# A change to a kernel

A Trainium2 kernel in Tile. Each change is traced through the code before it is run; then its result is given, and at the end why.

## The inputs

From the reference program:

~~~python
kernel_name = 'mk_adj_resnorm_d4_adj_512_45ee3c'
~~~

The reference program's inputs, by name, type and shape:

~~~text
x: float32 [2708, 512]
adj: float32 [2708, 2708]
L0_gnn_W: float32 [512, 512]
L0_gnn_b: float32 [512]
L1_gnn_W: float32 [512, 512]
L1_gnn_b: float32 [512]
L2_gnn_W_stack: float32 [2, 512, 1024]
L3_gnn_W: float32 [8, 512, 64]
L3_gnn_b: float32 [8, 64]
~~~

## The kernel

This version passes the check below. Parts that the changes do not touch are left out, as marked.

~~~python
from contextlib import ExitStack
import concourse.bass as bass
import concourse.tile as tile
from concourse import mybir
from concourse.masks import make_identity
from concourse._compat import with_exitstack
FP = mybir.dt.float32
FR = mybir.dt.float32r
BF = mybir.dt.bfloat16
I32 = mybir.dt.int32
U8 = mybir.dt.uint8
AF = mybir.ActivationFunctionType
# ... lines 13 to 16 left out
P = 128
N = 2708
D = 512
NB = 22
NP = NB * P
DC = D // P
BANK = 512
CH = [(0, 512), (512, 512), (1024, 512), (1536, 512), (2048, 384), (2432, 276)]
GROUPS = [(0, 4), (4, 8), (8, 12), (12, 16), (16, 19), (19, 22)]
# ... lines 26 to 29 left out
QUARTERS, QW = 4, P // 4
ONLY, REST = 2, 4
LISTS = QUARTERS * ONLY + REST
PAD = 16
PAIR = D + 2 * P
FAR = 4096
PAGES, WIDES = 87, 11
TWO = 3
# ... lines 38 to 67 left out
class Kernel:
    def __init__(self, ctx, tc, x_in, x_t, adj, adj_t, w0, b0, w1, b1, w2, w2_t, w3, b3, out):
# ... lines 70 to 76 left out
        self.small = ctx.enter_context(tc.tile_pool(name="small", bufs=4))
        scratch = ctx.enter_context(tc.tile_pool(name="scratch", bufs=1, space=DRAM))
# ... lines 79 to 103 left out
        self.turned = [
            [
                scratch.tile([P, DC, w], FP, tag=f"t{s}_{k}", name=f"t{s}_{k}")
                for k, (_, w) in enumerate(CH)
            ]
            for s in range(2)
# ... lines 110 to 136 left out
    def load_w(self, pool, src, width, name, bufs=1):
# ... lines 138 to 164 left out
        ps = pool.tile([P, DC, P], FP, tag="tr", name=f"tr_{name}")
# ... lines 166 to 169 left out
        ps = pool.tile([P, D], FP, tag="mm", name=f"mm_{name}")
# ... lines 171 to 175 left out
    def attention(self, before, after):
        nc, tc, small = self.nc, self.tc, self.small
        with ExitStack() as ctx:
# ... lines 179 to 182 left out
            rows, turned, wpool = pool("rows", 4), pool("turned", 3), pool("wpool", 1)
# ... lines 184 to 189 left out
            wst = gat.tile([P, DC, N], FP, tag="wst", name="wst")
# ... lines 191 to 256 left out
            def finish(i, acc, rden, last):
# ... lines 258 to 262 left out
                first = rows.tile([P, D], FP, tag="before", name=f"xb{i}", bufs=2)
# ... lines 264 to 268 left out
            for layer in range(2):
                w = self.load_w(wpool, self.w2[layer], 2 * D, f"w_2{layer}")
                for i in range(NB):
                    ps = self.transposed(ps_tr, x[i], f"x{i}")
                    xt = turned.tile([P, DC, P], FP, tag="t", name=f"xt{i}")
# ... lines 274 to 289 left out
    def general(self):
        nc, tc, small = self.nc, self.tc, self.small
        ones, ones_b, rdeg, dis = self.ones[:, 0:1], self.ones_b[:, 0:1], self.rdeg, self.dis
        def layer(number, source, weights, scale, bias, epilogue):
            with ExitStack() as ctx:
# ... lines 295 to 298 left out
                rows, turned = pool("g_rows", 4), pool("g_turned", 3)
# ... lines 300 to 308 left out
                for i in range(NB):
                    xt = turned.tile([P, DC, P], FP, tag="t", name=f"g_xt{i}")
# ... lines 311 to 316 left out
                def count(g, at):
                    some = ap.tile([P, NB, GW], BF, tag="some", name=f"some{g}", bufs=1)
# ... lines 319 to 323 left out
                    def rest():
                        for j in range(GW // P):
# ... lines 326 to 335 left out
                            nc.tensor.matmul(
                                ps[:, 1:2], part[:, bass.ts(j, P)], ones, start=True, stop=True
# ... lines 338 to 344 left out
                for g in range(NG):
                    at = ap.tile([P, NB, GW], FP, tag="at", name=f"g_at{number}_{g}")
                    nc.sync.dma_start(
                        at,
                        self.adj_t[:, bass.ts(g, GW)].rearrange("(c p) j -> p c j", p=P),
                    )
                    degrees = count(g, at) if number == 0 else None
                    for j in range(GW // P):
                        i = g * (GW // P) + j
                        acc = ps_acc.tile([P, D], FP, tag="acc", name=f"g_acc{number}_{i}")
                        for c in range(NB):
                            nc.tensor.matmul(
                                acc,
                                at[:, c, bass.ts(j, P)],
# ... lines 359 to 364 left out
                        r = rows.tile([P, D], FP, tag="row", name=f"g_r{number}_{i}")
                        o = rows.tile([P, D], FP, tag="o", name=f"g_o{number}_{i}")
# ... lines 367 to 385 left out
        given = [self.x_in[bass.ts(i, P), :] for i in range(NB)]
        layer(0, given, self.w0, None, self.b0, end0)
        layer(1, self.saved[0], self.w1, dis, self.b1, end1)
        self.attention(self.saved[1], self.saved[2])
        layer(3, self.saved[2], self.w3, None, self.b3, end3)
    def other_weights(self):
# ... lines 392 to 394 left out
        ):
            sums = self.small.tile([P, 2], FP, tag="bad_sum", name="bad_sum")
            total, some = sums[:, 0:1], sums[:, 1:2].bitcast(BF)[:, 0:1]
            nc.vector.tensor_reduce(total, self.bad, AX.X, ALU.add)
            nc.vector.tensor_scalar_min(some, total, 1.0)
            ps = ps_bad.tile([P, 1], FP, tag="bad", name="bad_ps")
            nc.tensor.matmul(ps, self.ones_b, some, start=True, stop=True)
            flag = self.small.tile([P, 1], I32, tag="flag", name="flag")
            nc.vector.tensor_scalar_min(flag, ps, 1.0)
        return nc.values_load(flag[0:1, 0:1])
def blocks_of(k):
    c0, cw = CH[k]
# ... lines 407 to 417 stand in the diff
    rest = [[QUARTERS * ONLY + t] for t in range(REST)]
    return rest + [[q * ONLY + t for q in range(QUARTERS)] for t in range(ONLY)]
def cost(columns):
    return 4 * columns / 2400
class Layer:
    def __init__(self, number, source, weights, bias):
        self.number, self.source, self.weights, self.bias = number, source, weights, bias
        self.hi, self.lo = [None] * NB, [None] * NB
        self.rows = [None] * NB
        self.acc, self.ht, self.done, self.part = {}, {}, {}, {}
# ... lines 428 to 430 left out
class Run:
    def __init__(self, *layers):
        self.layers, self.before, self.phase = layers, None, 0
        self.seq = [
            (ly, k, g) for ly in layers for k in range(len(CH)) for g in range(len(GROUPS))
        ]
class Fast:
# ... lines 438 to 441 left out
    def page(self, name, dtype=FP, shape=(P, BANK)):
        return self.pages.tile(list(shape), dtype, tag="page", name=name)
    def wide(self, name, shape=(P, D + P)):
        return self.wides.tile(list(shape), FP, tag="wide", name=name)
    def bank(self, half, name, shape=(P, BANK)):
        return self.banks[half % 2].tile(list(shape), FP, tag="bank", name=name)
    def run(self):
        kernel, nc = self.k, self.nc
        with ExitStack() as ctx:
# ... lines 451 to 455 left out
            self.banks = [pool(f"banks{h}", 4, space=PSUM) for h in range(2)]
            given = [kernel.x_in[bass.ts(i, P), :] for i in range(NB)]
            l0 = Layer(0, given, kernel.w0, kernel.b0)
            l1 = Layer(1, kernel.saved[0], kernel.w1, kernel.b1)
            l3 = Layer(3, kernel.saved[2], kernel.w3, kernel.b3)
            self.attention = attention = Attention(self)
            self.jobs, self.due, self.other, self.beats = [], None, 1, 0
# ... lines 463 to 468 stand in the diff
                if g == 1:
                    attention.project(attention.layers[0], 1)
            run = Run(l3)
            run.seq = [(l3, k, g) for k in range(TWO) for g in range(4)]
            run.seq += [(l3, k, g) for g in (4, 5) for k in range(2)]
            run.seq += [(l3, k, g) for k in range(2, TWO) for g in (4, 5)]
            run.seq += [(l3, k, g) for k in range(TWO, len(CH)) for g in range(len(GROUPS))]
            attention.run(self.early(run))
            for j in range(*GROUPS[5]):
                l3.rows[j] = attention.made[j]
# ... lines 479 to 482 left out
            for some in (parts[:-1], parts[-1:]):
                made = []
                for i, n, ps in some:
                    made.append((i, n, self.combine(ly, k, len(made), i, n, ps)))
                self.finish(ly, k, made)
    def work(self, engine):
        while self.jobs:
            job = self.jobs[0][1]
            if self.due is None:
                self.due = next(job)
            if self.due != engine:
                return
            self.due = next(job, None)
            if self.due is not None:
                return
            self.jobs.pop(0)
    def beat(self):
        self.beats += 1
        if self.beats % 3 != 1:
            self.work(("DVE", "", "PE")[self.beats % 3])
    def packed(self, k):
        while self.jobs and self.jobs[0][0] <= k:
            self.work("PE")
            self.work("DVE")
    def early(self, run):
        seq = run.seq
        yield True
        self.load(*seq[0])
        self.load(*seq[1])
        yield True
        self.prepare(*seq[0])
        yield True
        for t in range(4 * TWO):
# ... lines 516 to 518 left out
            if t < 2:
                self.attention.need(GROUPS[t + 2][1] - 1)
# ... lines 521 to 523 left out
            if t == 4 * TWO - 1:
                self.attention.need(GROUPS[4][1] - 1)
                for j in range(*GROUPS[4]):
                    ly.rows[j] = self.attention.made[j]
# ... lines 528 to 530 left out
            for n, j in enumerate(range(*GROUPS[g])):
# ... lines 532 to 552 left out
        for _ in self.normalizing(mv, rows):
# ... lines 554 to 563 left out
    def few(self, half, name, n, columns, weights, moving):
        ps = self.bank(half, name)
        for c in range(DC):
            self.nc.tensor.matmul(
                ps[c * QW : c * QW + n, :columns], weights(c), moving(c), start=True, stop=True
            )
        return ps
    def total(self, dst, ps, n, columns):
        part = lambda c: ps[c * QW : c * QW + n, :columns]
        self.nc.vector.tensor_copy(dst, part(0))
        for c in range(1, DC):
            self.nc.vector.tensor_add(dst, dst, part(c))
# ... lines 576 to 590 left out
        nc, cw = self.nc, CH[k][1]
# ... lines 592 to 602 left out
        ly.w = []
# ... lines 604 to 607 left out
        ly.bt = self.page(f"bias{ly.number}")
# ... lines 609 to 614 left out
    def halve(self, ly, j):
        nc = self.nc
        hi = self.page(f"xh{ly.number}_{j}", FR)
        lo = self.page(f"xl{ly.number}_{j}", FR)
        s = self.k.dis[:, j : j + 1] if ly.number == 1 else 1.0
        x = ly.rows[j]
        if j == NB - 1:
            x, s = self.fold(ly, x, s)
            hi, lo = hi[:, :P], lo[:, :P]
        nc.scalar.activation(hi, x, AF.Copy, scale=s)
        nc.vector.scalar_tensor_tensor(lo, x, s, hi.bitcast(FP), ALU.mult, ALU.subtract)
        ly.hi[j], ly.lo[j], ly.rows[j] = hi, lo, None
# ... lines 627 to 637 left out
    def load(self, ly, k, g):
        c0, cw = CH[k]
# ... lines 640 to 643 left out
        if ly.number == 0:
            tiles = []
            for j in js:
# ... lines 647 to 655 left out
                few = self.k.adj_t[j * P : j * P + QW, c0 : c0 + cw]
                for d in range(DC):
                    self.nc.sync.dma_start(at[d * QW : (d + 1) * QW, :cw], few)
            ly.done["at", k, g] = tiles
# ... lines 660 to 664 left out
        if ly.number == 0 and g == (2 if k else 4):
            xt = [self.page(f"xt{k}_{c}") for c in range(DC)]
# ... lines 667 to 673 left out
        (j0, j1), cw = GROUPS[g], CH[k][1]
        at = self.page(f"at{ly.number}_{k}_{g}", U8, (P, DC, cw))
# ... lines 676 to 678 left out
    def prepare(self, ly, k, g, between=None, late=False):
        nc, (c0, cw) = self.nc, CH[k]
# ... lines 681 to 684 left out
        for j, at in zip(range(*GROUPS[g]), ats):
# ... lines 686 to 706 left out
        (c0, cw), (j0, j1) = CH[k], GROUPS[g]
# ... lines 708 to 723 left out
        for _ in self.examining:
            pass
    def examine(self, ly, k, g, ats):
        nc, cw = self.nc, CH[k][1]
# ... lines 728 to 757 left out
    def multiply(self, ly, k, g, only=None, ds=range(DC)):
        nc, cw = self.nc, CH[k][1]
        blocks = only or range(*GROUPS[g])
        two = ly.number == 3 and k < TWO
        starts, stops = ((0, 16), (15, NB - 2)) if two else ((0,), (NB - 2,))
        if blocks[0] in starts and 0 in ds:
# ... lines 764 to 766 left out
        if blocks[-1] == NB - 1:
            blocks = blocks[:-1]
            for x in (ly.hi, ly.lo) if 0 in ds else ():
                for d in range(DC):
                    few = slice(d * QW, (d + 1) * QW)
# ... lines 772 to 791 left out
        nc, cw = self.nc, CH[k][1]
        ly.both = both = self.page(f"both{k}", BF)
# ... lines 794 to 796 left out
    def degree_ends(self, ly, k):
        nc, cw, both = self.nc, CH[k][1], ly.both
        i0, n = CH[k][0] // P, len(blocks_of(k))
        ps = self.bank(k + 1, f"deg{k}")
# ... lines 801 to 816 left out
        xt = ly.done["xt", k]
# ... lines 818 to 820 left out
        for _ in self.rsqrt(self.k.dis[:, i0 : i0 + n], cnt, DEG_EPS):
# ... lines 822 to 824 left out
    def evict(self, ly, k):
        nc, cw = self.nc, CH[k][1]
        ly.ht[k] = ht = []
        xt = ly.done.pop(("xt", k), None)
# ... lines 829 to 843 left out
        for i, lo, n in sorted(blocks_of(k), key=lambda b: b[2] > QW):
# ... lines 845 to 867 left out
        for i, _, _ in blocks_of(k):
# ... lines 869 to 872 left out
        for i, _, n in blocks_of(k):
# ... lines 874 to 881 left out
    def sum(self, ly, i, n, ps):
# ... lines 883 to 887 left out
        if n <= QW:
            t = self.page(f"mm_sb{ly.number}_{i}")
            self.total(t[:n], ps, n, D)
# ... lines 891 to 902 left out
    def finish(self, ly, k, parts):
        nc, out = self.nc, []
        for i, n, x in parts:
# ... lines 906 to 908 left out
            out.append((i, o, n))
        self.normalize(ly.mv[k], [(x, o, n) for (_, n, x), (_, o, _) in zip(parts, out)])
        for i, o, n in out:
            if ly.number == 3:
                nc.sync.dma_start(self.k.out[i * P : i * P + n, :], o[:n])
            else:
                rows = n if ly.number else P
                nc.gpsimd.dma_start(self.k.saved[ly.number][i][:rows], o[:rows])
        return sorted(out, key=lambda b: b[0])
    def begin(self):
        nc, t = self.nc, self.page("begin", BF)
        nc.vector.memset(t, 1.0)
        ps = self.bank(0, "begin")
        for _ in range(7):
            nc.tensor.matmul(ps, t[:, :P], t[:, :BANK], start=True, stop=True)
    def before_products(self, run, t):
        seq = run.seq
        ly, k, g = seq[t]
        if t == 0:
            mixing = self.attention.mix(0)
            next(mixing)
            self.begin()
# ... lines 931 to 938 left out
        if ly.number == 0 and k == len(CH) - 1:
            if g < 4:
                for j in range(*GROUPS[g]):
                    self.load_rows(run.layers[1], j)
# ... lines 943 to 945 left out
        if t + 1 < len(seq) and seq[t + 1][0].number == ly.number:
            late = ly.number == 1 and (k, g) < (0, len(GROUPS) - 1)
            note = self.prepare(*seq[t + 1], late=late)
            if late:
                self.notes.append(note)
        if ly.number == 0 and g == len(GROUPS) - 2:
            self.degrees(ly, k)
        if t == 0:
            for _ in mixing:
                pass
    def step(self, run, t):
        ly, k, g = run.seq[t]
        self.other = (k + 1) % 2
# ... lines 959 to 966 stand in the diff
            next(ends)
            self.multiply(ly, k, g, ds=range(2, DC))
        else:
            self.multiply(ly, k, g)
        if g == len(GROUPS) - 1 and k in ly.begun:
            self.evict(ly, k)
        wide = CH[k][1] == BANK
        if run.before and run.phase in ((1, 3, 4, 5) if wide else (1, 5)):
            self.work("PE")
        if run.before:
            self.ends(run, run.phase)
            run.phase += 1
            if run.phase in ((3, 4, 5) if wide else (4,)):
                self.work("DVE")
# ... lines 981 to 986 left out
        if g == len(GROUPS) - 1:
            if ly.number == 3:
                self.biased(ly, k)
            if ly.number == 0:
                if k == len(CH) - 1:
                    note = self.prepare(
                        *run.seq[t + 1], between=lambda: next(ends), late=True
                    )
                else:
                    next(ends)
                next(ends)
# ... lines 998 to 1003 stand in the diff
                for _ in ends:
                    pass
                self.checked()
            run.before, run.phase = (ly, k), 0
# ... lines 1008 to 1013 stand in the diff
    def ends(self, run, g):
        nc, (ly, k) = self.nc, run.before
        if g == 0:
            run.parts = self.project(ly, k)
            run.x = []
            if ly.number == 1 and k == len(CH) - 1:
                self.beat()
        if g in (0, 1):
            for i, n, ps in run.parts[:2] if g == 0 else run.parts[2:]:
                run.x.append((i, n, self.combine(ly, k, len(run.x), i, n, ps)))
        if g == 1:
            run.o = self.finish(ly, k, run.x)
            if ly.number == 0 and k == len(CH) - 1:
                for i, o, _ in run.o:
                    run.layers[1].rows[i] = o
        if ly.number == 1 and g == 2:
            rows = [(o, n) for _, o, n in run.o]
            self.turn(rows, k, k, f"x2t{k}", self.k.turned[0][k], nc.gpsimd)
    def index(self, k):
        nc, kernel = self.nc, self.k
        i0, n, nq = CH[k][0] // P, len(blocks_of(k)), QUARTERS
        plan = self.page(f"plan{k}", BF, (P, 6, n, NB))
        names = ("some", "a", "b", "kept", "row", "which")
        tile_ = lambda name: plan[:, names.index(name), :, :]
        one, four = [P, n, NB], [P, n, nq, NB]
        flat = lambda t: t.rearrange("p n q j -> p (n q) j")
        def running(f):
            m = f.shape[1]
            for e in range(5):
                to = ups[1 + e % 2][:, :m, :]
                nc.vector.tensor_add(
                    to[:, :, PAD:], f[:, :, PAD:], f[:, :, PAD - 2**e : PAD + NB - 2**e]
                )
                f = to
            return f
        def ranks(name, f, up):
            ps = self.bank(self.other, f"{name}{k}", [P, f.shape[1], NB])
# ... lines 1051 to 1053 left out
        def over_quarters(to, a, b, f):
            nc.vector.tensor_add(a, f[:, :, 0, :], f[:, :, 1, :])
            nc.vector.tensor_add(b, f[:, :, 2, :], f[:, :, 3, :])
            nc.vector.tensor_add(to, a, b)
        yield "DVE"
# ... lines 1059 to 1064 left out
        some, a, b = (tile_(t) for t in ("some", "a", "b"))
# ... lines 1066 to 1069 left out
        nc.vector.tensor_mul(only4, f, a.unsqueeze(2).to_broadcast(four))
        up = running(only)
        yield "PE"
        rank = ranks("rank", only, up)
        yield "DVE"
        keep = self.page(f"keep{k}", BF, four)
# ... lines 1076 to 1080 left out
        place4 = self.page(f"place4{k}", FP, four)
# ... lines 1082 to 1124 left out
        sums, t = both_sums[:, :, : 2 * LISTS], both_sums[:, :, 2 * LISTS :]
        for q in range(n):
            rows, both = self.one_hot(i0 + q, row[:, q, :], which[:, q, :])
            if q == 0:
                examine()
            yield "PE"
            ps = self.bank(self.other, f"list{i0 + q}", (P, 2 * LISTS))
            for j in range(NB):
                nc.tensor.matmul(
                    ps,
                    rows[j // 8][:, j % 8, :],
# ... lines 1136 to 1139 left out
            nc.scalar.copy(sums[:, q, :], ps)
            yield "DVE"
        nc.vector.scalar_tensor_tensor(
            t, sums[:, :, LISTS:], float(P), sums[:, :, :LISTS], ALU.mult, ALU.add
        )
        nc.vector.tensor_scalar_add(kernel.givers[:, i0 : i0 + n, :], t, float(NP - 1))
    def one_hot(self, s, row, which):
        nc, kernel = self.nc, self.k
        rows = []
        for j0 in range(0, NB, 8):
            w = min(8, NB - j0)
            at_row = self.page(f"at_row{s}_{j0}", BF, (P, 8, P))
            nc.vector.tensor_tensor(
                at_row[:, :w, :],
                kernel.upto.unsqueeze(1).to_broadcast([P, w, P]),
                row[:, j0 : j0 + w].unsqueeze(2).to_broadcast([P, w, P]),
                ALU.is_equal,
            )
            rows.append(at_row)
        marks = self.page(f"marks{s}", BF, (P, NB, 3 * LISTS))
        hit, both = marks[:, :, 2 * LISTS :], marks[:, :, : 2 * LISTS]
        nc.vector.tensor_tensor(
            hit,
            kernel.upto[:, :LISTS].unsqueeze(1).to_broadcast([P, NB, LISTS]),
            which.unsqueeze(2).to_broadcast([P, NB, LISTS]),
# ... lines 1165 to 1167 left out
        nc.vector.tensor_mul(
            both[:, :, LISTS:], hit, kernel.block.unsqueeze(2).to_broadcast([P, NB, LISTS])
        )
        return rows, both
class Chunk:
    def __init__(self, ly, k):
        self.ly, self.k, self.cw = ly, k, CH[k][1]
        self.name = f"{ly.number}_{k}"
        self.blocks = blocks_of(k)
        self.s, self.masks, self.ends = {}, {}, []
        self.half = self.cw // 2
        self.seven = k in SEVEN
# ... lines 1180 to 1182 left out
        self.apart = 2 if self.seven else 1
        self.fetched, self.rden = [], None
        self.x, self.first = {}, {}
        self.rows = set()
        self.mv = None
        self.to_weigh = []
        for q, (i, _, _) in enumerate(self.blocks):
            ts = lists_of(i)
            self.to_weigh += [(q, t, t is ts[0], t is ts[-1]) for t in ts]
        self.to_fetch = [(q, t) for q, ts, _, _ in self.to_weigh for t in ts]
        self.first_fetch = self.to_fetch[0]
class AttentionLayer:
    def __init__(self, number, pairs):
# ... lines 1196 to 1201 stand in the diff
        self.f, self.k, self.nc = fast, fast.k, fast.nc
        self.page, self.bank = fast.page, fast.bank
        tc = self.k.tc
        self.scratch = self.k.ctx.enter_context(
            tc.tile_pool(name="pairs", bufs=1, space=DRAM)
        )
        self.pairs = [
            [
                self.scratch.tile([NP, 2 * PAIR + D], FP, tag=f"p{a}{b}", name=f"pairs{a}{b}")
# ... lines 1211 to 1214 left out
        self.mixed = self.scratch.tile([DC, P, D], FP, tag="mixed", name="mixed")
        self.quarter = [
            [
                self.scratch.tile(
                    [2, P, pairs_of(k)[0] * P], FP, tag=f"q{a}_{k}", name=f"quarter{a}_{k}"
# ... lines 1220 to 1224 left out
        self.sums = [
            [
                self.scratch.tile([3, P, 2, 2 * P], FP, tag=f"u{a}_{k}", name=f"sums{a}_{k}")
# ... lines 1228 to 1231 left out
        self.layers = [AttentionLayer(a, self.pairs[a]) for a in range(2)]
        self.clock, self.fetch_free, self.pending = 0.0, 0.0, []
        self.left = None
        self.to_soften = []
    def blank(self):
        t, n = self.page("blank"), NP - N
        self.nc.gpsimd.memset(t, 0.0)
        for pairs in (p for ly in self.pairs for p in ly):
            self.nc.sync.dma_start(
                pairs[N:, : 2 * PAIR + D].rearrange("j (r d) -> j r d", d=D),
                t[:n, :].unsqueeze(1).to_broadcast([n, (2 * PAIR + D) // D, D]),
            )
    def begin(self, step):
        if step == 0:
            self.load_w(self.layers[0])
        else:
            self.load_xt(self.layers[0], step - 1)
            if step == 2:
                self.load_xt(self.layers[0], 2)
    def mix(self, a):
        nc = self.nc
        w = [[self.page(f"wt{a}_{h}_{c}") for c in range(DC)] for h in range(2)]
        for c in range(DC):
            for h in range(2):
                nc.sync.dma_start(w[h][c], self.k.w2_t[a, h, bass.ts(c, P), :])
        yield True
        ps = [self.bank(1 - a, f"mix{a}_{m}") for m in range(DC)]
        def end(m):
            t = self.page(f"mixed{a}_{m}")
            nc.scalar.copy(t, ps[m])
            if a == 0:
                nc.sync.dma_start(self.mixed[m], t)
            else:
                self.layers[a].mixed.append(t)
        for e in range(DC):
            for c, m in [(e, m) for m in range(DC)] if a == 0 else [(c, e) for c in range(DC)]:
                nc.tensor.matmul(
                    ps[m], w[1][c][:, bass.ts(m, P)], w[0][c], start=(c == 0), stop=(c == DC - 1)
# ... lines 1270 to 1272 left out
            self.advance(DC * cost(D))
            yield True
        for m in range(DC) if a == 0 else ():
            end(m)
    def load_w(self, ly):
        for c in range(DC):
            t = self.page(f"w2_{ly.number}_{c}")
            self.nc.sync.dma_start(t, self.k.w2[ly.number, bass.ts(c, P), :D])
            ly.w.append(t)
            if ly.number == 0:
                t = self.page(f"mixed_{c}")
                self.nc.sync.dma_start(t, self.mixed[c])
                ly.mixed.append(t)
    def load_xt(self, ly, k):
        if k >= len(CH) or k in ly.xt:
            return
        ly.xt[k] = xt = []
        for c in range(DC):
            t = self.page(f"xt2_{ly.number}_{k}_{c}")
            self.nc.sync.dma_start(
                t[:, : CH[k][1]], self.k.turned[ly.number][k][:, c, :]
            )
            xt.append(t)
# ... lines 1296 to 1302 stand in the diff
        for m in range(DC):
            ps = self.bank(0, f"wst{a}_{k}_{m}")
            for c in range(DC):
                nc.tensor.matmul(
                    ps[:, :cw],
                    ly.mixed[c][:, bass.ts(m, P)],
                    xt[c][:, :cw],
                    start=(c == 0),
                    stop=(c == DC - 1),
                )
            t = self.page(f"wst_sb{a}_{k}_{m}")
            nc.scalar.copy(t[:, :cw], ps[:, :cw])
# ... lines 1315 to 1350 stand in the diff
        cut = lambda t, c0: t[:, c0 : c0 + wide * P]
        return (
            [cut(w[c], 0) for c in range(2)],
            [cut(w[c], h) for c in range(2)],
            [cut(w[2 + c], 0) for c in range(2)],
            [cut(w[2 + c], h) for c in range(2)],
        )
    def sum_weights(self, ly, k):
        nc, a = self.nc, ly.number
        wide = pairs_of(k)[0] * P
        a11, a21, a12, a22 = self.quarters(ly, k)
        names = ("s1", "s2", "s4")
        if k < STREAMED:
            ly.streamed[k] = [self.page(f"{n}_{a}_{k}", FP, (P, 2, wide)) for n in names]
            tiles = {
                n: [t[:, c, :] for c in range(2)] for n, t in zip(names, ly.streamed[k])
            }
        else:
            t = self.page(f"s12_{a}_{k}", FP, (P, 4, P))
            free = CH[k][1]
            tiles = {
                "s1": [t[:, c, :] for c in range(2)],
                "s2": [t[:, 2 + c, :] for c in range(2)],
                "s4": [ly.wst[k][c][:, free : free + P] for c in range(2)],
            }
        for c in range(2):
            nc.vector.tensor_add(tiles["s1"][c], a21[c], a22[c])
            nc.vector.tensor_sub(tiles["s2"][c], tiles["s1"][c], a11[c])
            nc.vector.tensor_sub(tiles["s4"][c], a12[c], tiles["s2"][c])
            nc.sync.dma_start(self.quarter[ly.number][k][c], a21[c])
        ly.sums[k] = {"a11": a11, "a12": a12, "a22": a22, "s3": a21, **tiles}
        ly.plain.add(k)
    def keep_sums(self, ly, k):
        for n, t in enumerate(ly.streamed[k]):
            self.nc.sync.dma_start(self.sums[ly.number][k][n], t)
    def load_sums(self, ly, k):
        for n, name in enumerate(("s1", "s2", "s4")):
            t = self.page(f"{name}_{ly.number}_{k}", FP, (P, 2, 2 * P))
            self.nc.sync.dma_start(t, self.sums[ly.number][k][n])
            ly.sums[k][name] = [t[:, c, :] for c in range(2)]
    def replace(self, ly, k):
        if k in ly.plain:
            ly.plain.remove(k)
            t = ly.sums[k]
            for c in range(2):
                self.nc.vector.tensor_sub(t["s3"][c], t["a11"][c], t["s3"][c])
    def restore(self, ly, k):
        for c in range(2):
            self.nc.sync.dma_start(ly.sums[k]["s3"][c], self.quarter[ly.number][k][c])
        del ly.sums[k]
        ly.plain.add(k)
    def sum_moving(self, ch):
        nc, h, cw = self.nc, ch.half, ch.cw
        b = [t[:, :h] for t in ch.xt], [t[:, h:cw] for t in ch.xt]
        for n in ("t1", "t2", "t4"):
            t = self.page(f"{n}_{ch.name}", FP, (P, 2, h))
            ch.part[n] = [t[:, c, :] for c in range(2)]
        for c in range(2):
            t1, t2, t4 = (ch.part[n][c] for n in ("t1", "t2", "t4"))
            nc.vector.tensor_sub(t1, b[1][c], b[0][c])
            nc.vector.tensor_sub(t2, b[1][2 + c], t1)
            nc.vector.tensor_sub(t4, b[0][2 + c], t2)
        ch.part["b11"], ch.part["b21"], ch.part["b22"] = b[0][:2], b[0][2:], b[1][2:]
    def replace_moving(self, ch):
        h, cw = ch.half, ch.cw
# ... lines 1416 to 1432 stand in the diff
                t["sums"][w][c][:, bass.ts(b, P)],
                ch.part[x][c],
                start=(start and c == 0),
                stop=(c == 1),
                skip_group_check=not start,
            )
        self.advance(2 * cost(ch.half))
    def pair_steps(self, ch):
        nc, h, cw = self.nc, ch.half, ch.cw
        pairs = [(k, b) for k in range(len(CH)) for b in range(pairs_of(k)[0])]
        blocks = lambda p: [CH[p[0]][0] // P + p[1] + i * pairs_of(p[0])[0] for i in range(2)]
        groups = [p[0] for p in pairs if p[0] < STREAMED and p[1] == 0]
        following = ch.k + 1 in SEVEN
        def begin(n, p):
            name = f"{ch.name}_{p[0]}_{p[1]}"
            t = {"n": n, "b": p[1], "sums": dict(ch.ly.sums[p[0]]), "j": blocks(p), "name": name}
            t["y"] = self.bank(0, f"spy{name}")
            for i, j in zip(("s", "r"), t["j"]):
                t[i] = ch.s[j] = self.page(f"s{ch.name}_{j}")
            return t
        def ahead(t):
            self.product(ch, t, 2, t["y"][:, :h], start=True)
            self.product(ch, t, 5, t["y"][:, h:cw], start=True)
            nc.scalar.copy(t["r"][:, h:cw], t["y"][:, h:cw])
        def one(t):
            t["x"] = self.bank(t["n"] % 3 // 2, f"spx{t['name']}")[:, :h]
            self.product(ch, t, 1, t["x"], start=True)
            nc.scalar.copy(t["s"][:, :h], t["x"])
        def six(t):
            self.product(ch, t, 3, t["y"][:, h:cw])
            self.product(ch, t, 6, t["x"])
            nc.scalar.copy(t["s"][:, h:cw], t["x"])
        def seven(t):
            self.product(ch, t, 7, t["x"])
            t["v"] = self.page(f"v{t['name']}")
            nc.scalar.copy(t["v"][:, :h], t["x"])
        def four(t):
            self.product(ch, t, 4, t["x"])
            nc.scalar.copy(t["r"][:, :h], t["x"])
            ch.complete.append(t["j"][1])
        def first_block(t):
            nc.vector.tensor_add(t["s"][:, :cw], t["s"][:, :cw], t["y"][:, :cw])
            ch.complete.append(t["j"][0])
# ... lines 1476 to 1478 left out
        for n, p in enumerate(pairs):
# ... lines 1480 to 1482 left out
            t = begin(n, p)
# ... lines 1484 to 1486 left out
            yield "mid"
            one(t)
            if older:
                four(older)
            if ch.k and p[1] == 0 and p[0] + 1 in groups:
                self.load_sums(ch.ly, p[0] + 1)
            if following and p == pairs[-2]:
                self.load_sums(ch.ly, 0)
            yield "end"
            if old:
                seven(old)
            yield "mid"
# ... lines 1499 to 1509 left out
        self.left = rest
        yield "end"
    def load_moving(self, ch):
        ch.xt = []
# ... lines 1514 to 1519 left out
    def scores(self, ch, j):
        nc, n, cw = self.nc, rows_of(j), ch.cw
        kc = next(k for k in range(len(CH)) if j * P < CH[k][0] + CH[k][1])
        lo = j * P - CH[kc][0]
        s = self.page(f"s{ch.name}_{j}")
        ch.s[j] = s
        wst, name = ch.ly.wst[kc], f"sp{ch.name}_{j}"
# ... lines 1527 to 1536 left out
        ps = self.bank(0, name)
# ... lines 1538 to 1549 left out
        cw = ch.cw
# ... lines 1551 to 1569 left out
        ps = self.bank(1, f"tr_top{ch.name}", (P, DC, P))
        for q, (_, lo, n) in enumerate(ch.blocks):
            nc.tensor.transpose(ps[:n, q, :], ch.top[:, lo : lo + n], self.k.ident)
        mx = self.f.small.tile([P, DC], FP, tag="mx", name=f"mx{ch.name}")
        ch.wide = self.page(f"wide{ch.name}", FP, (P, DC, P))
# ... lines 1575 to 1585 left out
        ps = self.bank(1, f"tr_mx{ch.name}")
        for q, (_, lo, n) in enumerate(ch.blocks):
# ... lines 1588 to 1601 left out
    def soften(self, ch):
        nc, v, cw = self.nc, ch.softened, ch.cw
# ... lines 1604 to 1630 left out
        to = ch.ly.pairs[ch.k % 2][j * P : j * P + n, :]
# ... lines 1632 to 1645 left out
        ps = self.bank(1, f"den{ch.name}", (P, DC))
        for q, (_, lo, w) in enumerate(ch.blocks):
# ... lines 1648 to 1657 left out
    def fetch(self, ch):
        q, t = ch.to_fetch.pop(0)
        g = self.f.wide(f"g{ch.name}_{q}_{t}")
        i, _, w = ch.blocks[q]
# ... lines 1662 to 1664 left out
        first, width = (D + P + h * QW, D + P - h * QW) if q % 2 else (0, D + (h + 1) * QW)
# ... lines 1666 to 1672 left out
        begin = max(self.fetch_free, self.clock + (FIRST_LANDS if (q, t) == ch.first_fetch else 0))
# ... lines 1674 to 1679 left out
        i, _, w = ch.blocks[q]
# ... lines 1681 to 1691 left out
    def advance(self, us):
        self.clock += us
        while self.pending and self.pending[0][0] <= self.clock:
            self.pending.pop(0)[1]()
# ... lines 1696 to 1698 left out
    def weigh(self, wait=False):
# ... lines 1700 to 1704 left out
        q, ts, first, last = ch.to_weigh[0]
        if len(ch.fetched) < len(ts):
            return False
        if ch.fetched[len(ts) - 1][1] > self.clock and not wait:
# ... lines 1709 to 1719 left out
        for h, g in enumerate(gs):
            lo, m = (0, w) if len(gs) == 1 else (h * QW, QW)
# ... lines 1722 to 1736 left out
        nc, (i, _, w) = self.nc, ch.blocks[q]
# ... lines 1738 to 1762 left out
    def normalize(self, ch):
        work = self.f.normalizing(ch.mv, [(r, r, w) for r, w in ch.ends])
# ... lines 1765 to 1774 left out
        f.other = 1
# ... lines 1776 to 1783 left out
        for ly in self.layers:
# ... lines 1785 to 1804 left out
        for what in self.pair_steps(ch):
# ... lines 1806 to 1809 left out
    def layer(self, ly, chunks, fill):
# ... lines 1811 to 1866 left out
        done = self.clock + (2 if ly.number == 0 else 4)
# ... lines 1868 to 1877 left out
        for _ in fill:
# ... lines 1879 to 1888 left out
        ly = self.layers[1]
# ... lines 1890 to 1923 left out
    kernel = Kernel(ctx, tc, x_in, x_t, adj, adj_t, w0, b0, w1, b1, w2, w2_t, w3, b3, out)
# ... lines 1925 to 1929 left out
):
# ... lines 1931 to 1951 left out
    for name, a in given.items():
        a = np.ascontiguousarray(a)
        arrays[f"in_{name}"] = a
        args.append(
            nc.dram_tensor(
# ... lines 1957 to 1959 left out
    args.append(nc.dram_tensor("out", (N, D), FP, kind="ExternalOutput").ap())
# ... lines 1961 to 1964 left out
~~~

## The check

Each version is built for the chip and then run in the instruction-level simulator with its race detector on. The run must end, and the outputs must be finite and agree with the reference within bounds. A version can fail by a data race, a semaphore race, a deadlock, NaN or inf, wrong values, a read of memory that it has not written, or a refusal by the build. The simulator fills memory that was never written with NaN and refuses most reads of bytes that still belong to an earlier tile. Tile gives a tile its slot at its first write; tiles of one tag take their slots in the order in which the code first writes them, while other ready work may be reordered; a deadlock over slots is found when the kernel is built.

## Change 1, to the kernel above

~~~diff
--- before.py
+++ after.py
@@ -407,11 +407,26 @@
     return [(c0 // P + q, q * P, min(P, cw - q * P)) for q in range(-(-cw // P))]
 def pairs_of(k):
     return {4: (1, P), 5: (1, P)}.get(k, (2, 2 * P))
+PRODUCTS = {
+    1: ("a11", "b11"),
+    2: ("a12", "b21"),
+    3: ("s4", "b22"),
+    4: ("a22", "t4"),
+    5: ("s1", "t1"),
+    6: ("s2", "t2"),
+    7: ("s3", "t3"),
+}
+ORDERS = {
+    4: "1A 1B 2A 2B 5A 6A 5B 6B 7A 3A 7B 4A 3B 4B",
+    3: "1A 2A 5A D0 6A D1 D2 7A 3A D3 4A",
+    2: "1A 2A 5A 6A F 7A 3A 4A",
+}
 STREAMED = 4
 FIRST_LANDS = 16
 SOFT = NB + 2 * 2
 ALONE = 18
 SEVEN = [0, 1]
+PROJECTED = [0]
 def lists_of(i):
     if rows_of(i) <= QW:
         return [[QUARTERS * ONLY]] + [[t] for t in range(ONLY)]
@@ -463,6 +478,8 @@
             run = Run(l0, l1)
             for t in range(len(run.seq)):
                 self.step(run, t)
+            self.work("DVE")
+            self.other = 1
             attention.project(attention.layers[0], 0)
             for g in range(3):
                 self.ends(run, g)
@@ -959,8 +976,8 @@
         self.before_products(run, t)
         if ly.number == 0 and (k, g) == (1, 0):
             self.attention.blank()
-        if ly.number == 1 and k == len(CH) - 1 and g in (2, 3, 4):
-            self.attention.begin(g - 2)
+        if ly.number == 1 and k == len(CH) - 1 and g in (1, 2, 3):
+            self.attention.begin(g - 1)
         if ly.number == 0 and g == len(GROUPS) - 1:
             self.multiply(ly, k, g, ds=range(2))
             ends = self.degree_ends(ly, k)
@@ -998,6 +1015,11 @@
             while run.before and run.phase < 2:
                 self.ends(run, run.phase)
                 run.phase += 1
+            if ly.number == 1 and k == len(CH) - 1 and self.attention.layers[0].seven:
+                self.attention.sum_xt(self.attention.layers[0], 0)
+                sums = self.attention.sum_sides(self.attention.layers[0])
+                next(sums)
+                next(sums)
             if k in ly.acc:
                 self.evict(ly, k)
             if ly.number == 0:
@@ -1008,6 +1030,9 @@
             if ly.number == 0 and k == len(CH) - 1:
                 note()
                 self.load_weights(run.layers[1])
+            if ly.number == 1 and k == len(CH) - 1 and self.attention.layers[0].seven:
+                for _ in sums:
+                    pass
             if ly.number == 1:
                 self.jobs.append((k, self.index(k)))
                 self.work("DVE")
@@ -1196,6 +1221,8 @@
         self.number, self.pairs = number, pairs
         self.w, self.mixed, self.xt, self.wst = [], [], {}, {}
         self.sums, self.streamed, self.plain = {}, {}, set()
+        self.seven = number in PROJECTED
+        self.mix_sums, self.w_sums, self.xt_sums = {}, {}, {}
 class Attention:
     AHEAD = WIDES - 1
     def __init__(self, fast):
@@ -1296,7 +1323,161 @@
     def project(self, ly, k):
         for _ in self.project_steps(ly, k):
             self.f.beat()
+    def four(self, tiles, h, w):
+        return [[t[:, c0 : c0 + w] for t in tiles[f : f + 2]] for f in (0, 2) for c0 in (0, h)]
+    def sum_sides(self, ly):
+        yield from self.sum_side(ly, "mixed", ly.mixed, ly.mix_sums)
+        yield from self.sum_side(ly, "w", ly.w, ly.w_sums)
+    def sum_side(self, ly, name, tiles, a):
+        nc, h = self.nc, D // 2
+        m11, m12, m21, m22 = self.four(tiles, h, h)
+        a["a11"], a["a12"], a["a22"] = m11, m21, m22
+        for n in ("s1", "s2", "s3", "s4"):
+            t = self.page(f"{n}{name}{ly.number}", FP, (P, 2, h))
+            a[n] = [t[:, c, :] for c in range(2)]
+        for c in range(2):
+            nc.vector.tensor_add(a["s1"][c], m12[c], m22[c])
+        for c in range(2):
+            nc.vector.tensor_sub(a["s2"][c], a["s1"][c], m11[c])
+        yield True
+        for c in range(2):
+            nc.vector.tensor_sub(a["s3"][c], m11[c], m12[c])
+        for c in range(2):
+            nc.vector.tensor_sub(a["s4"][c], m21[c], a["s2"][c])
+        yield True
+    def sum_xt(self, ly, k):
+        if k >= len(CH):
+            return
+        nc, (wide, h) = self.nc, pairs_of(k)
+        w = wide * P
+        b11, b12, b21, b22 = self.four(ly.xt[k], h, w)
+        names = ("t1", "t2", "t4", "t3")
+        b = {}
+        if wide == 2:
+            for n in names[:3]:
+                t = self.page(f"{n}x{ly.number}_{k}", FP, (P, 2, w))
+                b[n] = [t[:, c, :] for c in range(2)]
+            b["t3"] = b12
+        else:
+            for two in (names[:2], names[2:]):
+                t = self.page(f"{two[0]}x{ly.number}_{k}", FP, (P, 4, w))
+                for i, n in enumerate(two):
+                    b[n] = [t[:, 2 * i + c, :] for c in range(2)]
+        for c in range(2):
+            nc.vector.tensor_sub(b["t1"][c], b12[c], b11[c])
+        for c in range(2):
+            nc.vector.tensor_sub(b["t2"][c], b22[c], b["t1"][c])
+        for c in range(2):
+            nc.vector.tensor_sub(b["t3"][c], b22[c], b12[c])
+        for c in range(2):
+            nc.vector.tensor_sub(b["t4"][c], b21[c], b["t2"][c])
+        b["b11"], b["b21"], b["b22"] = b11, b21, b22
+        ly.xt_sums[k] = b
+    def seventh(self, t, n):
+        nc, h = self.nc, D // 2
+        if n == 1:
+            t["x"] = self.bank(0, f"{t['name']}x")[:, :h]
+        if n == 2:
+            t["y"] = self.bank(0, f"{t['name']}y")
+        x, y = t["x"], t.get("y")
+        out = x if n in (1, 6, 7, 4) else y[:, :h] if n == 2 else y[:, h:]
+        a, b = (t[side][q] for side, q in zip(("a", "b_sums"), PRODUCTS[n]))
+        still, moved = (b, a) if t["turned"] else (a, b)
+        start = n in (1, 2, 5)
+        for c in range(2):
+            nc.tensor.matmul(
+                out,
+                still[c][:, bass.ts(t["b"], P)],
+                moved[c],
+                start=(start and c == 0),
+                stop=(c == 1),
+                skip_group_check=not start,
+            )
+        self.advance(2 * cost(h))
+        f, g = t["to"]
+        if t["turned"]:
+            to = {1: f[:, :h], 6: g[:, :h], 4: f[:, h:], 5: g[:, h:]}
+        else:
+            to = {1: f[:, :h], 6: f[:, h:], 4: g[:, :h], 5: g[:, h:]}
+        if n == 7:
+            v = self.page(f"{t['name']}v")
+            t["v"] = to[7] = v[:, :h]
+        if n in to:
+            nc.scalar.copy(to[n], out)
+        if n == 3 and t["turned"]:
+            nc.vector.tensor_add(f[:, :h], f[:, :h], y[:, :h])
+            nc.vector.tensor_add(g[:, :h], g[:, :h], y[:, h:])
+        elif n == 3:
+            nc.vector.tensor_add(f, f, y)
+        if n == 4:
+            nc.vector.tensor_add(g[:, h:], g[:, h:], t["v"])
+    def store_z(self, ly, i, n, z):
+        for b in range(2):
+            rows = ly.pairs[b][i * P : i * P + n, :]
+            self.nc.sync.dma_start(
+                bass.AP(rows.tensor, rows.offset, [rows.ap[0], (PAIR, 3), (1, D)]),
+                z[:n].unsqueeze(1).to_broadcast([n, 3, D]),
+            )
     def project_steps(self, ly, k):
+        nc, a, cw = self.nc, ly.number, CH[k][1]
+        xt = ly.xt[k]
+        if ly.seven and cw == BANK:
+            ly.wst[k] = [self.page(f"wst_sb{a}_{k}_{m}") for m in range(DC)]
+            pairs = [
+                {
+                    "name": f"wst{a}_{k}_{b}",
+                    "b": b,
+                    "to": (ly.wst[k][b], ly.wst[k][2 + b]),
+                    "turned": False,
+                }
+                for b in range(2)
+            ]
+            yield from self.in_turn(pairs, ly.mix_sums, ly.xt_sums[k])
+        else:
+            yield from self.direct_wst(ly, k)
+        self.sum_weights(ly, k)
+        if not ly.seven:
+            yield from self.direct_z(ly, k, blocks_of(k))
+            return
+        wide, h = pairs_of(k)
+        first = CH[k][0] // P
+        pairs = []
+        for b in range(wide):
+            blocks = [first + b, first + b + h // P]
+            to = [self.page(f"z_sb{a}_{i}") for i in blocks]
+            pairs.append(
+                {
+                    "name": f"z{a}_{k}_{b}",
+                    "b": b,
+                    "to": to,
+                    "turned": True,
+                    "blocks": blocks,
+                }
+            )
+        yield from self.in_turn(pairs, ly.w_sums, ly.xt_sums[k], ly, k)
+    def in_turn(self, pairs, a, b, ly=None, k=None):
+        nc = self.nc
+        for t in pairs:
+            t["a"], t["b_sums"] = a, b
+        left = blocks_of(k)[2 * len(pairs) :] if ly else []
+        order = ORDERS[2 * len(pairs) + len(left) if not left or left[0][2] == P else 2].split()
+        done = 0
+        for n, what in enumerate(order):
+            if what == "F":
+                self.direct_z_block(ly, k, *left[0])
+            elif what[0] == "D":
+                self.direct_z_block(ly, k, *left[0], cs=[int(what[1])])
+            else:
+                t = pairs["AB".index(what[1])]
+                self.seventh(t, int(what[0]))
+                if what[0] == "4" and ly:
+                    for i, z in zip(t["blocks"], t["to"]):
+                        self.store_z(ly, i, P, z)
+            if n == len(order) - 4 and ly:
+                self.sum_xt(ly, k + 1)
+            if n % 4 == 3 or n == len(order) - 1:
+                yield True
+    def direct_wst(self, ly, k):
         nc, a, cw = self.nc, ly.number, CH[k][1]
         xt = ly.xt[k]
         ly.wst[k] = []
@@ -1315,36 +1496,37 @@
             ly.wst[k].append(t)
             self.advance(DC * cost(cw))
             yield True
-        self.sum_weights(ly, k)
-        for i, lo, n in blocks_of(k):
-            z = self.page(f"z_sb{a}_{i}")
-            if n <= QW:
-                ps = self.f.few(
-                    0, f"z{a}_{i}", n, D, lambda c: xt[c][:, lo : lo + n], lambda c: ly.w[c]
-                )
-                self.f.total(z[:n], ps, n, D)
-            else:
-                ps = self.bank(0, f"z{a}_{i}")
-            for c in range(DC if n > QW else 0):
-                nc.tensor.matmul(
-                    ps[:n],
-                    xt[c][:, lo : lo + n],
-                    ly.w[c],
-                    start=(c == 0),
-                    stop=(c == DC - 1),
-                )
-            if n > QW and a == 0:
-                nc.scalar.copy(z[:n], ps[:n])
-            elif n > QW:
-                nc.vector.tensor_copy(z[:n], ps[:n])
-            for b in range(2):
-                rows = ly.pairs[b][i * P : i * P + n, :]
-                nc.sync.dma_start(
-                    bass.AP(rows.tensor, rows.offset, [rows.ap[0], (PAIR, 3), (1, D)]),
-                    z[:n].unsqueeze(1).to_broadcast([n, 3, D]),
-                )
-            self.advance((DC if n > QW else 1) * cost(D))
+    def direct_z(self, ly, k, blocks):
+        for b in blocks:
+            self.direct_z_block(ly, k, *b)
             yield True
+    def direct_z_block(self, ly, k, i, lo, n, cs=range(DC)):
+        nc, a, xt = self.nc, ly.number, ly.xt[k]
+        if n <= QW:
+            ps = self.f.few(
+                0, f"z{a}_{i}", n, D, lambda c: xt[c][:, lo : lo + n], lambda c: ly.w[c]
+            )
+        elif 0 in cs:
+            ly.z_bank = self.bank(0, f"z{a}_{i}")
+        for c in cs if n > QW else ():
+            nc.tensor.matmul(
+                ly.z_bank[:n],
+                xt[c][:, lo : lo + n],
+                ly.w[c],
+                start=(c == 0),
+                stop=(c == DC - 1),
+            )
+        self.advance((len(cs) if n > QW else 1) * cost(D))
+        if n > QW and DC - 1 not in cs:
+            return
+        z = self.page(f"z_sb{a}_{i}")
+        if n <= QW:
+            self.f.total(z[:n], ps, n, D)
+        elif a == 0:
+            nc.scalar.copy(z[:n], ly.z_bank[:n])
+        else:
+            nc.vector.tensor_copy(z[:n], ly.z_bank[:n])
+        self.store_z(ly, i, n, z)
     def quarters(self, ly, k):
         wide, h = pairs_of(k)
         w = ly.wst[k]
@@ -1416,17 +1598,8 @@
         ch.part["t3"] = [ch.xt[c][:, h:cw] for c in range(2)]
         for c in range(2):
             self.nc.vector.tensor_sub(ch.part["t3"][c], ch.part["b22"][c], ch.part["t3"][c])
-    PRODUCTS = {
-        1: ("a11", "b11"),
-        2: ("a12", "b21"),
-        3: ("s4", "b22"),
-        4: ("a22", "t4"),
-        5: ("s1", "t1"),
-        6: ("s2", "t2"),
-        7: ("s3", "t3"),
-    }
     def product(self, ch, t, n, out, start=False):
-        b, (w, x) = t["b"], self.PRODUCTS[n]
+        b, (w, x) = t["b"], PRODUCTS[n]
         for c in range(2):
             self.nc.tensor.matmul(
                 out,
~~~

### Trace

1. Hunks in order.
 - `PRODUCTS` becomes a module name, and `ORDERS` and `PROJECTED = [0]` are new.
 - `Fast.run` adds `self.work("DVE")` and `self.other = 1` before the first `project`.
 - `attention.begin` moves from g 2,3,4 to g 1,2,3.
 - The last step of layer 1 calls `sum_xt(…, 0)` and `sum_sides`.
 - `AttentionLayer` gains `seven` and three dicts.
 - New `four`, `sum_side`, `sum_xt`, `seventh`, `store_z`, `project_steps` and `in_turn` use tag "page" and half-0 banks.
 - `direct_wst` and `direct_z_block` are cut out of the old body.
 - `product` reads the module's `PRODUCTS`.

2. Algebra of the seven products. `four` returns top-left, top-right, bottom-left, bottom-right. Since `mixed` is the stationary operand, A is its transpose: a11=m11, a12=m21, a21=m12, a22=m22, as `a["a11"], a["a12"], a["a22"] = m11, m21, m22` sets. s1=m12+m22 is a21+a22, s2=s1-a11, s3=m11-m12 is a11-a21, s4=a12-s2. On the other side t1=b12-b11, t2=b22-t1, t3=b22-b12, t4=b21-t2. With t4 in this sign, c11=P1+P2, c12=P1+P6+P5+P3, c21=P1+P6+P7+P4, c22=P1+P6+P7+P5.

3. `seventh`, not turned. x collects 1, 6, 7, 4 in that order. The copies give f left=P1, f right=P1+P6, v=P1+P6+P7, g left=c21, g right=P5. At n=3, y is P2 | P5+P3, and `tensor_add(f, f, y)` gives c11 | c12. At n=4, g right plus v is c22. Every tile matches.

4. `seventh`, turned. still=b and moved=a give each product transposed, nodes on partitions. f holds left nodes: P1 then +P2 on the left, c21 from product 4 on the right. g holds right nodes: P1+P6, then +P5+P3 on the left, and P5+v on the right. These are c11, c21, c12, c22 transposed, with `blocks = [first + b, first + b + h // P]`: for k=0, b=1 blocks 1 and 3; for k=4 blocks 16 and 17.

5. Do the orders respect this? ORDERS[4]: A runs 1,2,5,6,7,3,4 and B runs 1,2,5,6,7,3,4. ORDERS[3] and [2] run A the same way. `store_z` comes after 4, when f and g are finished. k=4 has blocks of 128,128,128, so left=1 and the key is 3; k=5 leaves n=20, so the key is 2; k=0..3 have key 4. For wst, `ly=None` gives left=[] without calling `blocks_of`.

6. PSUM bits: does product 5's `start` damage y? The Trainium skill's PSUM page says a first matmul clears the written bits of the whole bank and not the data. Product 2 is finished by then and nothing adds to y left later. Product 3 adds on y right, whose bits product 5 has just set. x sees one start, then only additions. z_bank is its own bank with start at c=0. No clear lands in an open sum.

7. Operands. Each vector add has one PSUM input, y; copies are PSUM to SBUF on ScalarE; all outputs are fp32. Stationary slices are 128 wide, moving 256, output `[:, :256]`. In k=5 b22 is columns 128:256 of a page that was filled to 276. Legal throughout.

8. In-place t3: `b["t3"] = b12` overwrites `xt[k][0:2]` right half. Who reads xt[k] later? With wide=2 all four blocks are paired, wst goes through `xt_sums`, and `direct_z_block` is not called. For k=4,5, where `direct_wst` and the leftover block do read xt, t3 is in a page apart from xt's, shared with t4. Readers in left-out lines such as `load_moving` cannot be judged; that function starts with `ch.xt = []`, a list of its own.

9. First reads. `begin(0)` at g=1 loads w and mixed, `begin(1)` xt[0], `begin(2)` xt[1] and xt[2]. The sums run at g=5, so all exist by name. Two `next(sums)` finish the four mixed sums; the later loop finishes w. `turned[0][0..2]` were stored many steps earlier. `sum_xt(ly, k + 1)` inside k=0 needs xt[1], inside k=1 xt[2]: present. Inside k=2 it needs xt[3], one chunk sooner than the former code did; the lines calling `load_xt` there are left out, so that point remains open.

10. Banks of half 0, four slots. wst takes 1A x, 1B x, 2A y, 2B y: exactly four. A's y is released by 3A's add, A's x by 4A's copy, B's after 3B and 4B. z's first four tiles then wait only on earlier work. ORDERS[3] takes x, y, z_bank, three in all; ORDERS[2] likewise with `few`. Could a beat take a half-0 slot meanwhile? `ranks` and the list bank use `self.bank(self.other, …)`, and `self.other = 1` is set before `project`; otherwise k=5 would have left 0. That line closes it for k=0 and 1. For k=2..5 of layer 0 the interleaving is in left-out lines; `f.other = 1` is printed there, and whether `pair_steps` holds `spy` banks between those yields cannot be seen.

11. Pages, 87 slots. `begin` one group earlier takes 8 at g=1, after group 0's last use gives back 8 hi/lo pages; g=2 takes 4 and g=3 takes 8, each against 8 freed. At g=5 the sums take 3+8 after the products of the last group are issued. Later 8 sums stay through the projections of k=0 to 3 and the four of w through k=5, with 3 (or 2) per chunk of xt. A full total cannot be formed from the printed lines.

12. Beats: wst yields at n=3,7,11,13 and z the same, 8 per chunk as formerly (4+4). The added `work("DVE")` returns at once if the job is due on PE. The job order is unchanged.

13. Layer 1: `seven` is false, so `direct_wst`, `sum_weights`, `direct_z` run as formerly. z's page is now taken after the matmuls; `ly.z_bank` is set when `0 in cs`, before use.

14. Weighing. The arithmetic, operands, flags and names hold. The riskiest printed access is the four-bank hold during beats, closed by `self.other = 1` and by each bank's release preceding the next set; the in-place t3 is closed by the separate t3 for k=4,5. What could still fail is slot pressure, a deadlock over pages or banks in the left-out attention schedule. No printed line leads there, so a pass is forecast.

Verdict before the run: it passes the check (chance of passing: 69 in 100).

### Result

The version passed the check. It also gave the right result on a Trainium2 chip.

## Why change 1 passed

A near version deadlocked:

~~~text
DeadlockException: Deadlock detected!
Tile list10_6136 (needed by I-6137, InstMatmult from kernel.py::54) is waiting for a slot of tag 'bank' of pool 'banks0' (bufs=4); all of that tag's slots are held by wst0_0_0x_6110, wst0_0_0y_6118, wst0_0_1x_6114, wst0_0_1y_6121.
If the tiles on a line above must be live at the same time, raise bufs= for their tag or give some of them another tag.
  line 2132, in kernel: with tile.TileContext(nc) as tc:
~~~

From that version to this one:

~~~diff
--- before.py
+++ after.py
@@ -479,4 +479,6 @@
             for t in range(len(run.seq)):
                 self.step(run, t)
+            self.work("DVE")
+            self.other = 1
             attention.project(attention.layers[0], 0)
             for g in range(3):
@@ -975,6 +977,6 @@
         if ly.number == 0 and (k, g) == (1, 0):
             self.attention.blank()
-        if ly.number == 1 and k == len(CH) - 1 and g in (2, 3, 4):
-            self.attention.begin(g - 2)
+        if ly.number == 1 and k == len(CH) - 1 and g in (1, 2, 3):
+            self.attention.begin(g - 1)
         if ly.number == 0 and g == len(GROUPS) - 1:
             self.multiply(ly, k, g, ds=range(2))
~~~

The place that the message points to is the first `attention.project`. `ORDERS[4]` opens with `1A 1B 2A 2B`, and each takes a bank of half 0: two x and two y, four tiles on `bufs=4`. Then `n % 4 == 3` yields and a beat may run a pending index job, which takes `self.bank(self.other, f"list{i0 + q}", …)`. The last step has k=5, so `self.other = (k + 1) % 2` leaves 0, the same pool. The added `self.other = 1`, printed before `attention.project(attention.layers[0], 0)`, sends the list tile to `banks1` instead.

The near version lacks that line. Its message shows the result: `list10_6136` waits for 'bank' of `banks0`, held by `wst0_0_0x`, `wst0_0_1x`, `wst0_0_0y`, `wst0_0_1y`. Those free only after products 3 and 4, which the code writes later; the list's matmul likely stands ahead of them on TensorE.

The rule comes from the message: a tile needs a free slot of its pool and tag. The added `self.work("DVE")` stands in the same hunk; it moves the job on if its next part is due on DVE, but does not choose the pool. No run separates the two lines, or the earlier `attention.begin`, which takes no bank.

The trace in hindsight. The forecast was right. Step 10 decided it: it counted the four held banks and closed the clash with `self.other = 1`, and the near version's message names the same four tiles.

Step 12's "z the same, 8 per chunk" is false for the last two chunks: wst comes from `direct_wst` there, with four yields but not at those n, and z yields 3 times for k=4 (7 in all) and 2 times for k=5 (6 in all, formerly 7). Step 7's "Each vector add has one PSUM input, y" is false: the add of `t["v"]` at n=4 and the `s1` add have none; both stay legal. Its "output `[:, :256]`" is false for products 3 and 5, which write `y[:, h:]`, also 256 wide.

The pass settles the doubts left open on unprinted lines: the unprinted readers of xt in step 8, the load of xt[3] in step 9, later banks in step 10, and the page total in step 11.

To carry over. When a change holds every slot of a PSUM tag across a yield, list what the interleaved job may allocate there and check which pool its selector variable points to at that moment, including the value left by the preceding loop.
